# A change to a kernel

A Trainium2 kernel in raw Bass. Each change is traced through the code before it is run; then its result is given, and at the end why.

## The inputs

From the reference program:

~~~python
kernel_name = 'mk_gnn_resnorm_d2_gnn_r8_3ee653'
~~~

The reference program's inputs, by name, type and shape:

~~~text
x: float32 [6250, 64]
src: int32 [200000]
dst: int32 [200000]
edge_type_32: int32 [200000]
edge_weight: float32 [200000]
L0_gnn_weight: float32 [4, 64, 64]
L0_gnn_w_comp: float32 [32, 4]
L0_gnn_bias: float32 [64]
L1_gnn_W: float32 [64, 64]
L1_gnn_b: float32 [64]
~~~

## The kernel

This version passes the check below. Parts that the changes do not touch are left out, as marked.

~~~python
import concourse.bass as bass
from concourse import mybir
from contextlib import ExitStack
N = 6250
E = 200000
D = 64
R = 32
B = 4
P = 128
CH = 8
U = 3
WIN = 44
CHUNKS = -(-E // P)
ITERS = CHUNKS // (CH * U)
TAIL = CHUNKS - ITERS * CH * U
GROUPS = ITERS * U + 1
BLOCKS = -(-CHUNKS // P)
LEFT = CHUNKS - (BLOCKS - 1) * P
TURN = 4
TURNS = -(-BLOCKS // TURN)
STEPS = (ITERS + 1) * U
TILES = -(-N // P)
WB = 107
DEG_WIN = 2 * P
NPAD = TILES * P + max(WIN, WB)
BATCH = 7
BATCHES = TILES // BATCH
HALF = B // 2
EXTRA = -(-N // WIN)
DENSE = U * CH
QUAD = 4
QUADS = CH // QUAD
QUARTERS = U * QUADS
DENSE_CHUNKS = ITERS * DENSE
SPREAD = 7
LANE = P // QUAD
LEAST = 91
BLK = TILES * WB
# ... lines 39 to 44 left out
TURNED_AT = (11, 20, 29, 39, 48, 57)
# ... lines 46 to 53 left out
OPEN = (8, 18, 27, 36, 46, 55)
# ... lines 55 to 58 left out
BANKS = 4
# ... lines 60 to 73 left out
        last = max([e for e in QUOTA if TURNED_AT[e] + 2 <= i], default=0)
# ... lines 75 to 82 left out
    rest = []
# ... lines 84 to 88 left out
UNITS = [unit for step in range(ITERS * U) for unit in VISITS[step]] + LEFT_OVER + REST
BEGUN = [sum(len(VISITS[m]) for m in range(n)) for n in range(ITERS * U + 1)]
# ... lines 91 to 115 left out
LAST = N - (TILES - 1) * P
def gnn_two_layers(nc, x, src, dst, etype, eweight, w0, w_comp, bias0, w1, bias1, out):
    f32 = mybir.dt.float32
    i32 = mybir.dt.int32
# ... lines 120 to 123 left out
    AX = mybir.AxisListType
    table = nc.dram_tensor("x1_table", (TILES * P, D), f32, kind="Internal").ap()
# ... lines 126 to 128 left out
    SRC, DST, TYPE, WEIGHT = range(4)
    COLUMN = {SRC: 0, DST: 1, WEIGHT: 2}
    ctx = ExitStack()
    with ctx:
# ... lines 133 to 136 left out
        def sem(name):
            return ctx.enter_context(nc.semaphore(name))
        ident = sb("ident", [P, P])
        ones = sb("ones", [P, P + 1])
# ... lines 141 to 149 left out
        worst = sb("worst", [P, 2])
        last_offsets = sb("last_offsets", [1, ITERS])
        edges = sb("edges", [P, 3, CHUNKS])
        sources, dests, weights = (edges[:, COLUMN[a], :] for a in (SRC, DST, WEIGHT))
# ... lines 154 to 170 left out
        deg_iota = ones[:, 1:P + 1].bitcast(f16)
# ... lines 172 to 193 left out
        dst_by_group = setup_words(2 * P * CH).bitcast(i32).rearrange("p (h e) -> p h e", h=2)
        key_iota_f = setup_words(2 * KEYS).rearrange("p (v t) -> p v t", t=2)
        key_pairs = setup_words(KEYS).bitcast(f16).rearrange("p (v t) -> p v t", t=2)
        diag = setup_words(4 * P).rearrange("p (d e) -> p d e", d=4)
# ... lines 198 to 204 left out
        first_lanes = setup_words(2 * CH * LANE).rearrange("p (h c l) -> p h c l", h=2, l=LANE)
        first_nodes = setup_words(2 * CH * SPREAD).rearrange("p (h c w) -> p h c w", h=2, w=SPREAD)
# ... lines 207 to 216 left out
        base = first_room[0:1, key_words_at[3] + CHUNKS:key_words_at[3] + CHUNKS + GROUPS]
# ... lines 218 to 220 left out
        not_early = sb("not_early", [1, 1])
        early_flag = sb("early_flag", [1, 1], i32)
        bounds = sb("bounds", [1, 5])
        zero = sb("zero", [P, 1])
# ... lines 225 to 232 left out
        x_nodes = sb("x_nodes", [P, TILES, D])
        room = sb("room", [P, 2 * BLK])
        edge_rows = room[:, 0:3 * BLOCKS * P].rearrange("p (a t e) -> p a t e", a=3, t=BLOCKS)
        blocks_out = room[:, :].rearrange("p (b h w) -> p b h w", b=2, h=TILES)
        h_nodes = room[:, 0:TILES * D].rearrange("p (t f) -> p t f", f=D)
        partials = sb("partials", [P, 2, WB])
        acc_room = sb("acc_room", [P, HALF * NPAD])
        acc0 = acc_room[:, 0:HALF * NPAD].rearrange("p (b n) -> p b n", b=HALF)
# ... lines 241 to 266 left out
        std = sb("std", [P, BATCH])
# ... lines 268 to 272 left out
        turn_ps = [types_ps, coefs_ps]
# ... lines 274 to 285 left out
        node_ps = pb("node_ps", [P, 512])
# ... lines 287 to 289 left out
        window_ps, parts_ps = sums_ps[0], sums_ps[1]
        y_ps = [window_ps, parts_ps]
        deg_keys_ps = sums_ps[2]
        x_loaded = sem("x_loaded")
        params_loaded = sem("params_loaded")
        dst_loaded = sem("dst_loaded")
        consts_ready = sem("consts_ready")
        pool_step = sem("pool_step")
        params_zeroed = sem("params_zeroed")
        diag_ready = sem("diag_ready")
        bases_spread = sem("bases_spread")
        passes_ready = sem("passes_ready")
        start_step = sem("start_step")
        bases_read = sem("bases_read")
        base_ready = sem("base_ready")
        base_again = sem("base_again")
        rows_loaded = {a: sem(f"rows_loaded{a}") for a in (SRC, DST, WEIGHT)}
        rows_are_float = {a: sem(f"rows_are_float{a}") for a in (SRC, DST)}
        types_loaded = [sem(f"types_loaded{r}") for r in range(2)]
        type_step = sem("type_step")
# ... lines 310 to 315 stand in the diff
        idx_ready = sem("idx_ready")
        gathers_begun = sem("gathers_begun")
        counts_reset = sem("counts_reset")
# ... lines 319 to 342 left out
        early_step = sem("early_step")
        early_ready = sem("early_ready")
# ... lines 345 to 351 left out
        firsts_ready = sem("firsts_ready")
        row_counted = sem("row_counted")
        rows_known = sem("rows_known")
        keys_spread = sem("keys_spread")
        window_keys_ready = sem("window_keys_ready")
# ... lines 357 to 390 left out
        deg_iota_ready = sem("deg_iota_ready")
        degs_summed = sem("degs_summed")
        degs_taken = sem("degs_taken")
        y_stored = sem("y_stored")
# ... lines 395 to 409 left out
        START_ITERS = [(i0, min(i0 + 512 // DENSE, ITERS)) for i0 in range(0, ITERS, 512 // DENSE)]
        START_BANKS = [dense_ps[0][:, :], node_ps[:, :], parts_ps[:, :], window_ps[:, 400:512]]
        def slot_is_free(step):
            return step + FREE - (U - 1)
        def load_passes(engine):
            engine.wait_ge(passes_ready, 1)
            return engine.value_load(n_passes[0:1, 0:1], min_val=1, max_val=EXTRA + 1)
        def load_early(engine):
            engine.wait_ge(early_ready, 1)
            return engine.value_load(early_flag[0:1, 0:1], min_val=0, max_val=1)
        def turned_before(h):
# ... lines 421 to 439 stand in the diff
                load_rows(sp, a)
            sp.wait_ge(params_zeroed, 2)
            for j in range(4):
                sp.dma_start(wc_blocks[R * j:R * j + R, j, 0:B], w_comp[:, :]).then_inc(params_loaded, 16)
            for h in range(2):
                sp.dma_start(w0_sb[D * h:D * h + D, :, :], w0[HALF * h:HALF * h + HALF].rearrange("b i o -> i b o")).then_inc(params_loaded, 16)
            sp.dma_start(w1_deg[0:D, 0:D], w1[:, :]).then_inc(params_loaded, 16)
            for h in range(2):
                sp.dma_start(w1_twice[D * h:D * h + D, :], w1[:, :]).then_inc(params_loaded, 16)
# ... lines 449 to 455 stand in the diff
            passes = load_passes(sp)
            early = load_early(sp)
            whole_types = etype[0:ITERS * U * CH * P].rearrange("(i q c e) -> i q c e", q=QUARTERS, c=4, e=P)
            last_types = etype[ITERS * U * CH * P:CHUNKS * P].rearrange("(c e) -> c e", e=P)
# ... lines 460 to 469 left out
            def store_block(b, h):
                done = tiles_done(h)
                sp.wait_ge(chunk_copied, b * DENSE + DENSE + FREE_BANKS)
                sp.dma_start(block_table[bass.ds(b * P, P), done * WB:BLK],
                             blocks_out[:, h % 2, done:TILES, :].rearrange("p h w -> p (h w)")).then_inc(blocks_stored[h % 2], 16)
# ... lines 475 to 492 left out
            with sp.If(early == 1):
# ... lines 494 to 510 left out
                at = BEGUN[-1] + n_early_slots
# ... lines 512 to 516 left out
            with sp.If(early == 0):
                with sp.Fori(0, passes) as k:
                    for i in range(2):
                        load_types(k, i, i)
                    with sp.Fori(0, ITERS // 2 - 1) as m:
                        for r in range(2):
                            load_types(k, m * 2 + (r + 2), r)
                    load_types(k, ITERS - 1, 0)
                    load_last_types(k, 1)
                sp.sem_inc(room_free, 1)
# ... lines 527 to 534 stand in the diff
            nc.gpsimd.memset(ident[:, :], 0.0).then_inc(pool_step, 1)
            pool.wait_ge(pool_step, 2)
            nc.gpsimd.affine_select(out=ident[:, :], in_=ident[:, :], compare_op=ALU.not_equal, fill=1.0, base=0,
                                    pattern=[[-1, P]], channel_multiplier=1).then_inc(consts_ready, 1)
            nc.gpsimd.iota(node_of_deg[:, :], pattern=[[0, 1]], base=0, channel_multiplier=1,
                           allow_small_or_imprecise_dtypes=True).then_inc(row_counted, 1)
            nc.gpsimd.iota(window_row[:, :, :], pattern=[[0, B], [1, WIN]], base=1, channel_multiplier=0,
                           allow_small_or_imprecise_dtypes=True).then_inc(row_counted, 1)
            nc.gpsimd.iota(places[:, 0, 0, :, :], pattern=[[SPREAD, B], [0, WIN]], base=0, channel_multiplier=0,
                           allow_small_or_imprecise_dtypes=True).then_inc(row_counted, 1)
            nc.gpsimd.iota(type_steps, pattern=[[0, 4], [1, R]], base=0, channel_multiplier=0,
                           allow_small_or_imprecise_dtypes=True).then_inc(consts_ready, 1)
            nc.gpsimd.iota(win_iota_sb[:, :], pattern=[[1, WIN]], base=0, channel_multiplier=0,
                           allow_small_or_imprecise_dtypes=True).then_inc(consts_ready, 1)
            nc.gpsimd.iota(win_steps, pattern=[[WIN, EXTRA]], base=WIN, channel_multiplier=0,
                           allow_small_or_imprecise_dtypes=True).then_inc(consts_ready, 1)
# ... lines 551 to 561 stand in the diff
                for j in range(chunks):
# ... lines 563 to 568 stand in the diff
                pool.sem_inc(gathers_begun, 1)
                pool.inc_swdge_sem(rows_gathered, PER_PASS, mode="sub")
# ... lines 571 to 583 stand in the diff
            with pool.Fori(0, passes) as k:
                gather_all(0, k)
            early = load_early(pool)
            def preset(b):
                ts = tiles_of(b)
                pool.wait_ge(x1_normed, b + 1)
                nc.gpsimd.tensor_tensor(h_nodes[:, ts, :], x_nodes[:, ts, :], bias1_bc[:, :].unsqueeze(1).to_broadcast([P, BATCH, D]),
# ... lines 591 to 610 left out
        def _(act):
            load_rows(act, SRC)
            edge = P * CH
            act.dma_start(next_first[:, 0, :], dst[edge:edge + P * edge].rearrange("(g e) -> g e", e=edge)[:, 0:4]).then_inc(nexts_loaded, 16)
            last = GROUPS - 2 - P
            act.dma_start(next_first[0:last, 1, :],
                          dst[(P + 1) * edge:(P + 1 + last) * edge].rearrange("(g e) -> g e", e=edge)[:, 0:4]).then_inc(nexts_loaded, 16)
            act.dma_start(next_first[last:last + 1, 1, 0:1],
# ... lines 619 to 640 stand in the diff
                act.wait_ge(rows_read, step + 1 + FREE)
                act.wait_ge(group_summed, step - 1 + FREE)
                nc.scalar.copy(parts[:, q, :, :], parts_ps[:, 0:QUADS * D].rearrange("p (k f) -> p k f", f=D)).then_inc(part_copied, count)
            def take_root(layer, b):
                act.wait_ge(var_ready, layer * BATCHES + b + 1)
                nc.scalar.activation(std[:, :], var_eps[:, :], ACT.Sqrt).then_inc(std_ready, 1)
# ... lines 647 to 650 left out
            def store_x1(b):
                act.wait_ge(x1_normed, b + 1)
                act.dma_start(table[b * BATCH * P:(b + 1) * BATCH * P, :].rearrange("(t p) f -> p t f", p=P),
                              x_nodes[:, tiles_of(b), :]).then_inc(x1_stored, 16)
            def clear_upper(b):
                act.wait_ge(nodes_out, b + 1)
                cols = slice(b * BATCH * P, (b + 1) * BATCH * P)
                nc.scalar.copy(acc1[D:P, cols], zero[D:P, 0:1].to_broadcast([P - D, BATCH * P])).then_inc(upper_cleared, 1)
            def copy_self(b, part, bank):
                t0, t1 = ((0, 4), (4, BATCH))[part]
# ... lines 661 to 692 left out
            with act.If(early == 1):
                def index(i, s):
                    index_group(rows_read, i * U + s, i * U + s, s, CH, 1)
# ... lines 696 to 709 left out
                for i in range(FIRST_REGULAR, ITERS):
                    turned = TURNED_AT.index(i - 1) if i - 1 in TURNED_AT else None
# ... lines 712 to 750 left out
            with act.If(early == 0):
# ... lines 752 to 765 left out
                with act.Fori(0, passes) as k:
                    step0 = (k + passes) * STEPS
# ... lines 768 to 777 left out
        def _(pe):
            pe.sem_inc(group_summed, FREE)
            pe.sem_inc(rows_read, FREE)
# ... lines 781 to 838 stand in the diff
            early = load_early(pe)
            def look_up_coefs(step, s, chunks, count):
                pe.wait_ge(types_hot, step + 1 + FREE_TYPES)
# ... lines 842 to 913 left out
            def transform(layer, b, bank):
                for t in range(BATCH):
                    cols = slice((b * BATCH + t) * P, (b * BATCH + t + 1) * P)
                    if layer == 0:
                        to = bank[:, t * D:(t + 1) * D]
# ... lines 919 to 923 left out
            def turn_x1(b, part, bank):
                t0, t1 = ((0, 4), (4, BATCH))[part]
# ... lines 926 to 972 left out
            with pe.If(early == 1):
# ... lines 974 to 992 left out
                for i in range(FIRST_REGULAR, ITERS):
                    turns = TURNED_AT.index(i) if i in TURNED_AT else None
                    turned = TURNED_AT.index(i - 1) if i - 1 in TURNED_AT else None
# ... lines 996 to 1054 left out
                bank = dense_ps[len(UNITS) % BANKS]
# ... lines 1056 to 1063 left out
            with pe.If(early == 0):
# ... lines 1065 to 1073 left out
                pe.wait_ge(window_added, passes * STEPS + FREE)
# ... lines 1075 to 1083 left out
                with pe.Fori(0, passes) as k:
# ... lines 1085 to 1087 left out
                    with pe.Fori(0, ITERS) as i:
# ... lines 1089 to 1091 left out
                pe.wait_ge(window_added, passes * 2 * STEPS + FREE)
                for b in range(BATCHES):
                    if b:
                        pe.wait_ge(nodes_read, BATCHES + b)
# ... lines 1096 to 1102 stand in the diff
            dve.wait_ge(params_zeroed, 1)
            for j in range(4):
                nc.vector.memset(wc_blocks[R * j:R * j + R, j, B:B + 1], 1.0)
            nc.vector.memset(deg_columns[:, :], 1.0)
            nc.vector.memset(deg_of_groups[:, :], 0.0)
            nc.vector.memset(zero[:, :], 0.0)
            nc.vector.memset(w1_deg[0:D, D:D + 1], 0.0)
            nc.vector.memset(w1_deg[D:D + 1, 0:D], 0.0)
            nc.vector.memset(w1_deg[D:D + 1, D:D + 1], 1.0).then_inc(params_zeroed, 1)
# ... lines 1112 to 1140 left out
            known_step(nc.vector.scalar_tensor_tensor(node_of_row[:, :], basis_of_row[:, :], -float(LANE), node_of_deg[:, :], ALU.mult, ALU.add))
            whole_parts(basis_of_row[:, :], node_of_row[:, :], SPREAD)
            known_step(nc.vector.scalar_tensor_tensor(node_of_row[:, :], basis_of_row[:, :], -float(SPREAD), node_of_row[:, :], ALU.mult, ALU.add))
            known_step(nc.vector.tensor_scalar(basis_of_row[:, :], basis_of_row[:, :], float(SPREAD), None, ALU.mult))
            row_of = places[:, 0, 0, :, :]
            known_step(nc.vector.tensor_scalar(row_of, row_of, basis_of_row[:, 0:1], None, ALU.is_equal))
            known_step(nc.vector.tensor_tensor(window_row[:, :, :], window_row[:, :, :], row_of, ALU.mult))
            known_step(nc.vector.tensor_scalar(window_row[:, :, :], window_row[:, :, :], -1.0, None, ALU.add))
# ... lines 1149 to 1155 stand in the diff
                nc.vector.tensor_reduce(lo_of[0:n, h, :], of_chunks, AX.X, ALU.min)
                nc.vector.tensor_reduce(hi_of[0:n, h, :], of_chunks, AX.X, ALU.max)
                nc.vector.tensor_copy(first_of[0:n, h, :], of_chunks[:, :, 0]).then_inc(start_step, 1)
            dve.wait_ge(start_step, 3)
            for h in range(2):
                n = P if h == 0 else GROUPS - P
                nc.vector.tensor_reduce(lo[0:n, h:h + 1], lo_of[0:n, h, :], AX.X, ALU.min)
                nc.vector.tensor_reduce(hi[0:n, h:h + 1], hi_of[0:n, h, :], AX.X, ALU.max).then_inc(start_step, 1)
            dve.wait_ge(start_step, 5)
            nc.vector.tensor_tensor(span[:, :], hi[:, :], lo[:, :], ALU.subtract).then_inc(start_step, 1)
            dve.wait_ge(start_step, 6)
            dve.wait_ge(consts_ready, 6)
            for h in range(2):
                nc.vector.tensor_scalar(diag[:, h, :], ident[:, :], lo[:, h:h + 1], None, ALU.mult).then_inc(diag_ready, 1)
                nc.vector.tensor_scalar(diag[:, 2 + h, :], ident[:, :], span[:, h:h + 1], None, ALU.mult).then_inc(diag_ready, 1)
            nc.vector.tensor_copy(first_lanes, first_of[:, :, :].unsqueeze(3).to_broadcast([P, 2, CH, LANE])).then_inc(firsts_ready, 1)
            nc.vector.tensor_copy(first_nodes, first_of[:, :, :].unsqueeze(3).to_broadcast([P, 2, CH, SPREAD])).then_inc(firsts_ready, 1)
# ... lines 1173 to 1210 left out
            whole = GROUPS - 1
# ... lines 1212 to 1219 left out
            nc.vector.tensor_scalar(deg_keys[0:rows, whole:GROUPS], deg_keys_ps[0:rows, whole:GROUPS], node_of_deg[0:rows, 0:1], None,
                                    ALU.add).then_inc(window_keys_ready, 1)
            for b, at in enumerate(TURNED_AT):
                last = nc.vector.tensor_reduce(least_behind[:, b:b + 1], first_base[0:1, (at - 1) * U + 1:GROUPS], AX.X, ALU.min)
            last.then_inc(early_step, 1)
            dve.wait_ge(early_step, 1)
            for b in range(BATCHES - 1):
                nc.vector.tensor_scalar(reached[:, b:b + 1], least_behind[:, b:b + 1], float((b + 1) * BATCH * P), None, ALU.is_lt)
                at = (OPEN[b] - 1) * U
                last = nc.vector.tensor_scalar(reached[:, BATCHES - 1 + b:BATCHES + b], first_base[0:1, at:at + 1],
                                               float((b + 1) * BATCH * P - WB), None, ALU.is_gt)
            last.then_inc(early_step, 1)
            dve.wait_ge(early_step, 2)
            nc.vector.tensor_reduce(not_early[:, :], reached[:, :], AX.X, ALU.add).then_inc(early_step, 1)
            dve.wait_ge(early_step, 3)
# ... lines 1235 to 1270 stand in the diff
            nc.vector.tensor_tensor(wc_rest, wc_blocks[:, :, :], wc_part[0][:, :, :], ALU.subtract).then_inc(wc_step, 1)
            dve.wait_ge(wc_step, 1)
            nc.vector.tensor_copy(wc_part[1][:, :, :], wc_rest).then_inc(wc_ready, 1)
# ... lines 1274 to 1280 stand in the diff
            early = load_early(dve)
            def take_locals():
                nc.vector.tensor_tensor(tail_local[:, :], dests[:, DENSE_CHUNKS:CHUNKS], first_base[:, GROUPS - 1:GROUPS].to_broadcast([P, TAIL]),
                                        ALU.subtract).then_inc(windows_known, 1)
# ... lines 1285 to 1291 stand in the diff
                nc.vector.tensor_tensor(dests[:, DENSE_CHUNKS:CHUNKS], dests[:, DENSE_CHUNKS:CHUNKS], window_ps[:, 508:508 + TAIL],
                                        ALU.subtract).then_inc(chunks_local, 1)
                dve.wait_ge(chunks_local, len(START_ITERS) + 1)
            def take_starts():
                dve.wait_ge(starts_copied, 1)
                nc.vector.tensor_tensor(start_room, starts[0:1, :, :], starts[0:1, :, 0:1].to_broadcast([1, ITERS, DENSE]),
                                        ALU.subtract).then_inc(starts_ready, 1)
                dve.wait_ge(starts_ready, 1)
                nc.vector.tensor_scalar(offsets[:, :, :], start_room, 0.0, float(WB - SPREAD), ALU.max, ALU.min).then_inc(offsets_ready, 1)
            def make_keys(piece):
# ... lines 1302 to 1306 left out
                hi, rest, to_next = key_room[0][:, 0:n, :], key_room[1][:, 0:n, :], key_room[2][:, 0:n, 0:DENSE - 1]
                done = piece * KEY_STEPS
                at = [0]
                def step(instruction):
                    at[0] += 1
                    instruction.then_inc(key_step, 1)
                    dve.wait_ge(key_step, done + at[0])
# ... lines 1314 to 1432 left out
            def first_windows(done):
                whole = (GROUPS - 1) * CH
# ... lines 1435 to 1470 left out
            def end_norm(layer, b):
# ... lines 1472 to 1475 left out
                dve.wait_ge(var_ready, layer * BATCHES + b + 1)
                dve.wait_ge(std_ready, layer * BATCHES + b + 1)
# ... lines 1478 to 1480 left out
                step(nc.vector.scalar_tensor_tensor(rstd[:, :], newton, 1.5, rstd[:, :], ALU.add, ALU.mult), 10)
                if b < BATCHES - 1:
                    step(nc.vector.scalar_tensor_tensor(neg_mean_rstd[:, :], mean[:, :], -1.0, rstd[:, :], ALU.mult, ALU.mult), 11)
                    dve.sem_inc(norm_ready, 1)
                else:
                    step(nc.vector.tensor_tensor(nodes[:, ts, :], nodes[:, ts, :], mean[:, :].unsqueeze(2).to_broadcast([P, BATCH, D]),
                                                 ALU.subtract), 11)
                    nc.vector.tensor_tensor(nodes[:, ts, :], nodes[:, ts, :], rstd[:, :].unsqueeze(2).to_broadcast([P, BATCH, D]),
# ... lines 1489 to 1495 stand in the diff
                ts = tiles_of(b)
                above = acc0[:, 1, b * BATCH * P:b * BATCH * P + BATCH * D].rearrange("p (t f) -> p t f", f=D)
                dve.wait_ge(nodes_out, b + 1)
                nc.vector.tensor_tensor(above, bank[:, 0:BATCH * D].rearrange("p (t f) -> p t f", t=BATCH),
# ... lines 1500 to 1502 left out
                nc.vector.tensor_tensor(x_nodes[:, ts, :], x_nodes[:, ts, :], above, ALU.add).then_inc(x1_step, 1)
                dve.wait_ge(x1_step, 2 * b + 2)
                take_stats(0, b)
            def invert_degs(to, degs, scratch, done):
                nc.vector.tensor_scalar(scratch, degs, 0.0, None, ALU.is_gt)
                nc.vector.tensor_scalar(to, degs, TINY, None, ALU.max).then_inc(deg_step, 1)
                dve.wait_ge(deg_step, done + 1)
                nc.vector.reciprocal(to, to).then_inc(deg_step, 1)
                dve.wait_ge(deg_step, done + 2)
                nc.vector.tensor_tensor(to, to, scratch, ALU.mult).then_inc(deg_step, 1)
                dve.wait_ge(deg_step, done + 3)
            def take_y(b, rows):
                ts = tiles_of(b)
                dve.wait_ge(nodes_out, BATCHES + b + 1)
                nc.vector.tensor_tensor(y_room, rows, inv_deg[:, tiles_of(b)].unsqueeze(2).to_broadcast([P, BATCH, D]), ALU.mult).then_inc(nodes_read, 1)
# ... lines 1518 to 1522 left out
            with dve.If(early == 1):
# ... lines 1524 to 1548 left out
                def find_tiles():
# ... lines 1550 to 1556 left out
                    rows, whole = CH * SPREAD, ITERS * U
# ... lines 1558 to 1753 left out
~~~

## The check

Each version is built for the chip and then run in the instruction-level simulator with its race detector on. The run must end, and the outputs must be finite and agree with the reference within bounds. A version can fail by a data race, a semaphore race, a deadlock, NaN or inf, wrong values, a read of memory that it has not written, or a refusal by the build. The simulator fills memory that was never written with NaN and refuses most reads of bytes that still belong to an earlier tile.

## Change 1, to the kernel above

~~~diff
--- before.py
+++ after.py
@@ -310,6 +310,8 @@
         wc_step = sem("wc_step")
         wc_ready = sem("wc_ready")
         sources_ready = sem("sources_ready")
+        first_rows_loaded = sem("first_rows_loaded")
+        weights_ready = sem("weights_ready")
         acc_zeroed = sem("acc_zeroed")
         rows_turned = sem("rows_turned")
         edges_ready = sem("edges_ready")
@@ -421,19 +423,26 @@
             return sum(at < h for at in TURNED_AT)
         def tiles_of(b):
             return slice(b * BATCH, (b + 1) * BATCH)
+        def even(n):
+            return [(0, n - n % 16), (n - n % 16, n)]
         def load_rows(queue, a):
             to = edge_rows[:, COLUMN[a], :, :] if a == WEIGHT else edge_rows[:, COLUMN[a], :, :].bitcast(i32)
             rows = edge_arrays[a].rearrange("(c e) -> c e", e=P)
             whole = (BLOCKS - 1) * P
-            queue.dma_start(to[:, 0:BLOCKS - 1, :], rows[0:whole, :].rearrange("(t p) e -> p t e", p=P)).then_inc(rows_loaded[a], 16)
+            cuts = (0, TURN, BLOCKS - 1) if a == SRC else (0, BLOCKS - 1)
+            for t0, t1 in zip(cuts, cuts[1:]):
+                loaded = first_rows_loaded if (a, t0) == (SRC, 0) else rows_loaded[a]
+                queue.dma_start(to[:, t0:t1, :], rows[t0 * P:t1 * P, :].rearrange("(t p) e -> p t e", p=P)).then_inc(loaded, 16)
             queue.wait_ge(room_zeroed, 1)
-            queue.dma_start(to[0:LEFT, BLOCKS - 1, :], rows[whole:CHUNKS, :]).then_inc(rows_loaded[a], 16)
+            for p0, p1 in even(LEFT):
+                queue.dma_start(to[p0:p1, BLOCKS - 1, :], rows[whole + p0:whole + p1, :]).then_inc(rows_loaded[a], 16)
         @block.sync
         def _(sp):
             sp.dma_start(dst_by_group[:, 0, :], dst[0:P * P * CH].rearrange("(g e) -> g e", g=P)).then_inc(dst_loaded, 16)
             rest = GROUPS - 1 - P
-            sp.dma_start(dst_by_group[0:rest, 1, :],
-                         dst[P * P * CH:(GROUPS - 1) * P * CH].rearrange("(g e) -> g e", g=rest)).then_inc(dst_loaded, 16)
+            of_rest = dst[P * P * CH:(GROUPS - 1) * P * CH].rearrange("(g e) -> g e", g=rest)
+            for p0, p1 in even(rest):
+                sp.dma_start(dst_by_group[p0:p1, 1, :], of_rest[p0:p1, :]).then_inc(dst_loaded, 16)
             sp.dma_start(dst_by_group[rest:rest + 1, 1, :],
                          dst[(CHUNKS - CH) * P:CHUNKS * P].rearrange("(g e) -> g e", g=1)).then_inc(dst_loaded, 16)
             for a in (DST, WEIGHT):
@@ -449,7 +458,8 @@
             sp.dma_start(bias0_bc[:, :], bias0.rearrange("(a o) -> a o", a=1).to_broadcast([P, D])).then_inc(params_loaded, 16)
             sp.dma_start(bias1_bc[:, :], bias1.rearrange("(a o) -> a o", a=1).to_broadcast([P, D])).then_inc(params_loaded, 16)
             sp.dma_start(x_nodes[:, 0:TILES - 1, :], x[0:(TILES - 1) * P, :].rearrange("(t p) f -> p t f", p=P)).then_inc(x_loaded, 16)
-            sp.dma_start(x_nodes[0:LAST, TILES - 1, :], x[(TILES - 1) * P:N, :]).then_inc(x_loaded, 16)
+            for p0, p1 in even(LAST):
+                sp.dma_start(x_nodes[p0:p1, TILES - 1, :], x[(TILES - 1) * P + p0:(TILES - 1) * P + p1, :]).then_inc(x_loaded, 16)
             for r in range(2):
                 sp.sem_inc(blocks_stored[r], 16)
                 sp.sem_inc(partials_stored[r], 16 * FIRST_PARTIAL[r])
@@ -527,8 +537,9 @@
             sp.wait_ge(y_normed, BATCHES)
             sp.dma_start(out[(BATCHES - 1) * BATCH * P:(TILES - 1) * P, :].rearrange("(t p) f -> p t f", p=P),
                          h_nodes[:, (BATCHES - 1) * BATCH:TILES - 1, :]).then_inc(y_stored, 16)
-            sp.dma_start(out[(TILES - 1) * P:N, :], h_nodes[0:LAST, TILES - 1, :]).then_inc(y_stored, 16)
-            sp.wait_ge(y_stored, 16 * (BATCHES + 1))
+            for p0, p1 in even(LAST):
+                sp.dma_start(out[(TILES - 1) * P + p0:(TILES - 1) * P + p1, :], h_nodes[p0:p1, TILES - 1, :]).then_inc(y_stored, 16)
+            sp.wait_ge(y_stored, 16 * (BATCHES + 2))
         @block.gpsimd
         def _(pool):
             nc.gpsimd.memset(ones[:, 0:P], 1.0).then_inc(pool_step, 1)
@@ -551,11 +562,6 @@
             nc.gpsimd.memset(gathered_rows[:, :, :, D:D + 1], 1.0).then_inc(consts_ready, 1)
             nc.gpsimd.iota(key_iota_f, pattern=[[1, KEYS], [0, 2]], base=0, channel_multiplier=0,
                            allow_small_or_imprecise_dtypes=True).then_inc(consts_ready, 1)
-            nc.gpsimd.memset(acc0[:, :, :], 0.0).then_inc(acc_zeroed, 1)
-            pool.wait_ge(bases_spread, 1)
-            nc.gpsimd.iota(deg_iota, pattern=[[1, DEG_WIN]], base=0, channel_multiplier=0,
-                           allow_small_or_imprecise_dtypes=True).then_inc(deg_iota_ready, 1)
-            passes = load_passes(pool)
             def gather_group(step, s, chunks, rows):
                 pool.wait_ge(idx_ready, step + 1)
                 pool.sem_inc(gathers_begun, 1)
@@ -563,6 +569,12 @@
                     pool.indirect_dma_start(gathered_rows[:, s, j, 0:D], None, rows,
                                             bass.IndirectOffsetOnAxis(ap=idx[:, s, j:j + 1], axis=0)
                                             ).then_inc(rows_gathered[s], 16)
+            for s in range(U):
+                gather_group(s, s, CH, x[:, :])
+            pool.wait_ge(bases_spread, 1)
+            nc.gpsimd.iota(deg_iota, pattern=[[1, DEG_WIN]], base=0, channel_multiplier=0,
+                           allow_small_or_imprecise_dtypes=True).then_inc(deg_iota_ready, 1)
+            passes = load_passes(pool)
             pool.sem_inc(counts_reset, 1)
             def reset_counts(kk):
                 pool.wait_ge(group_summed, kk * STEPS + FREE)
@@ -571,13 +583,17 @@
                 pool.drain().then_inc(counts_reset, 1)
             def gather_all(layer, k):
                 step0 = (k + passes if layer else k) * STEPS
+                rows = table[:, :] if layer else x[:, :]
                 if layer:
                     reset_counts(k + passes)
+                    for s in range(U):
+                        gather_group(step0 + s, s, CH, rows)
                 else:
                     with pool.If(k > 0):
                         reset_counts(k)
-                rows = table[:, :] if layer else x[:, :]
-                with pool.Fori(0, ITERS) as i:
+                        for s in range(U):
+                            gather_group(step0 + s, s, CH, rows)
+                with pool.Fori(1, ITERS) as i:
                     for s in range(U):
                         gather_group(step0 + i * U + s, s, CH, rows)
                 gather_group(step0 + ITERS * U, 0, TAIL, rows)
@@ -619,22 +635,40 @@
                           dst[(GROUPS - 1) * edge:(GROUPS - 1) * edge + 1].rearrange("(g e) -> g e", e=1)).then_inc(nexts_loaded, 16)
             act.dma_start(next_first[last + 1:last + 2, 1, 0:1],
                           dst[CHUNKS * P - 1:CHUNKS * P].rearrange("(g e) -> g e", e=1)).then_inc(nexts_loaded, 16)
-            act.wait_ge(params_zeroed, 2)
-            nc.scalar.activation(std[:, 0:1], zero[:, :], ACT.Sqrt)
-            act.wait_ge(rows_loaded[SRC], 32)
             rows = edge_rows[:, SRC, :, :]
-            nc.scalar.copy(rows[:, 0:BLOCKS - 1, :], rows[:, 0:BLOCKS - 1, :].bitcast(i32)).then_inc(rows_are_float[SRC], 1)
-            nc.scalar.copy(rows[0:LEFT, BLOCKS - 1, :], rows[0:LEFT, BLOCKS - 1, :].bitcast(i32)).then_inc(rows_are_float[SRC], 1)
-            for m, t in enumerate(range(0, BLOCKS, TURN)):
+            def take_sources(m):
+                t = m * TURN
                 n = min(TURN * P, CHUNKS - t * P)
                 act.wait_ge(rows_turned, m + 1)
                 nc.scalar.copy(sources[:, t * P:t * P + n], turn_ps[m % 2][:, 0:n]).then_inc(sources_ready, 1)
-            act.wait_ge(sources_ready, TURNS)
             def index_group(done, step, g, s, chunks, count):
                 act.wait_ge(done, slot_is_free(step))
                 nc.scalar.copy(idx[:, s, 0:chunks], sources[:, bass.ds(g * CH, chunks)]).then_inc(idx_ready, count)
+            act.wait_ge(first_rows_loaded, 16)
+            nc.scalar.copy(rows[:, 0:TURN, :], rows[:, 0:TURN, :].bitcast(i32)).then_inc(rows_are_float[SRC], 1)
+            take_sources(0)
+            act.wait_ge(sources_ready, 1)
             for s in range(U):
                 index_group(rows_read, s, s, s, CH, 1)
+            act.wait_ge(rows_loaded[SRC], 48)
+            nc.scalar.copy(rows[:, TURN:BLOCKS - 1, :], rows[:, TURN:BLOCKS - 1, :].bitcast(i32)).then_inc(rows_are_float[SRC], 1)
+            nc.scalar.copy(rows[0:LEFT, BLOCKS - 1, :], rows[0:LEFT, BLOCKS - 1, :].bitcast(i32)).then_inc(rows_are_float[SRC], 1)
+            act.wait_ge(rows_loaded[DST], 48)
+            rows = edge_rows[:, COLUMN[DST], :, :]
+            nc.scalar.copy(rows[:, 0:BLOCKS - 1, :], rows[:, 0:BLOCKS - 1, :].bitcast(i32)).then_inc(rows_are_float[DST], 1)
+            nc.scalar.copy(rows[0:LEFT, BLOCKS - 1, :], rows[0:LEFT, BLOCKS - 1, :].bitcast(i32)).then_inc(rows_are_float[DST], 1)
+            for m in range(1, TURNS):
+                take_sources(m)
+            act.wait_ge(sources_ready, TURNS)
+            act.wait_ge(params_zeroed, 2)
+            nc.scalar.activation(std[:, 0:1], zero[:, :], ACT.Sqrt)
+            for h in range(HALF):
+                last = nc.scalar.copy(acc0[:, h, :], zero[:, 0:1].to_broadcast([P, NPAD]))
+            last.then_inc(acc_zeroed, 1)
+            for m, t in enumerate(range(0, BLOCKS, TURN)):
+                n = min(TURN * P, CHUNKS - t * P)
+                act.wait_ge(rows_turned, 2 * TURNS + m + 1)
+                nc.scalar.copy(weights[:, t * P:t * P + n], turn_ps[m % 2][:, 0:n]).then_inc(weights_ready, 1)
             passes = load_passes(act)
             early = load_early(act)
             def copy_part(step, q, count):
@@ -781,58 +815,60 @@
             pe.sem_inc(dense_summed, FREE_HOTS)
             pe.sem_inc(block_applied, FIRST_APPLIED)
             pe.wait_ge(consts_ready, 6)
-            turned = 0
-            for a in (SRC, DST, WEIGHT):
-                if a == WEIGHT:
-                    pe.wait_ge(rows_loaded[a], 32)
-                else:
-                    pe.wait_ge(rows_are_float[a], 2)
-                for t0 in range(0, BLOCKS, TURN):
-                    if a == SRC and turned >= 2:
-                        pe.wait_ge(sources_ready, turned - 1)
-                    elif turned > TURNS + 1:
-                        pe.wait_ge(edges_ready, turned - TURNS - 1)
-                    for t in range(t0, min(t0 + TURN, BLOCKS)):
-                        n = min(P, CHUNKS - t * P)
-                        last = nc.tensor.transpose(turn_ps[turned % 2][:, (t - t0) * P:(t - t0) * P + n],
-                                                   edge_rows[0:n, COLUMN[a], t, :], ident[0:n, 0:n])
+            def turn_rows(a, banks):
+                for m in banks:
+                    n = (SRC, DST, WEIGHT).index(a) * TURNS + m
+                    if n >= 2 * TURNS + 2:
+                        pe.wait_ge(weights_ready, n - 2 * TURNS - 1)
+                    elif n >= TURNS + 2:
+                        pe.wait_ge(edges_ready, n - TURNS - 1)
+                    elif n >= 2:
+                        pe.wait_ge(sources_ready, n - 1)
+                    for t in range(m * TURN, min(m * TURN + TURN, BLOCKS)):
+                        rows = min(P, CHUNKS - t * P)
+                        at = t % TURN * P
+                        last = nc.tensor.transpose(turn_ps[n % 2][:, at:at + rows], edge_rows[0:rows, COLUMN[a], t, :], ident[0:rows, 0:rows])
                     last.then_inc(rows_turned, 1)
-                    turned += 1
-                if a == SRC:
-                    pe.wait_ge(diag_ready, 4)
-                    for h in range(2):
-                        n = P if h == 0 else GROUPS - P
-                        nc.tensor.matmul(node_ps[:, P * h:P * h + n], ones[:, 0:P], diag[:, h, 0:n], start=True, stop=True)
-                        last = nc.tensor.matmul(node_ps[:, 256 + P * h:256 + P * h + n], ones[:, 0:P], diag[:, 2 + h, 0:n],
-                                                start=True, stop=True)
-                    pe.wait_ge(firsts_ready, 3)
-                    for h in range(2):
-                        last = nc.tensor.matmul(node_ps[:, 452:453], ones[:, 0:P], worst[:, h:h + 1], start=(h == 0), stop=(h == 1))
-                    last.then_inc(bases_spread, 1)
-                    for h in range(2):
-                        n = P if h == 0 else GROUPS - 1 - P
-                        at = P * h
-                        for k in range(QUADS):
-                            firsts = first_lanes[0:n, h, QUAD * k:QUAD * k + QUAD, :].rearrange("p c l -> p (c l)")
-                            nc.tensor.matmul(window_ps[:, k * GROUPS + at:k * GROUPS + at + n], firsts, ident[0:n, 0:n], start=True, stop=True)
-                        firsts = first_nodes[0:n, h, :, :].rearrange("p c w -> p (c w)")
-                        nc.tensor.matmul(deg_keys_ps[0:CH * SPREAD, at:at + n], firsts, ident[0:n, 0:n], start=True, stop=True)
-                    n, at = GROUPS - P, GROUPS - 1
-                    nc.tensor.matmul(window_ps[0:TAIL * LANE, at:at + 1], first_lanes[0:n, 1, CH - TAIL:CH, :].rearrange("p c l -> p (c l)"),
-                                     ident[0:n, n - 1:n], start=True, stop=True)
-                    nc.tensor.matmul(deg_keys_ps[0:TAIL * SPREAD, at:at + 1], first_nodes[0:n, 1, CH - TAIL:CH, :].rearrange("p c w -> p (c w)"),
-                                     ident[0:n, n - 1:n], start=True, stop=True).then_inc(keys_spread, 1)
-                    pe.wait_ge(sources_ready, TURNS)
-                if a == DST:
-                    pe.wait_ge(edges_ready, TURNS)
-                    pe.wait_ge(bases_read, 1)
-                    pe.wait_ge(window_keys_ready, 1)
-                    for bank, (i0, i1) in zip(START_BANKS, START_ITERS):
-                        nc.tensor.matmul(bank[:, 0:(i1 - i0) * DENSE], ident[:, 0:1].to_broadcast([P, P]),
-                                         dests[:, i0 * DENSE:i1 * DENSE], start=True, stop=True).then_inc(starts_spread, 1)
-                    nc.tensor.matmul(window_ps[:, 508:508 + TAIL], ident[:, 0:1].to_broadcast([P, P]),
-                                     dests[:, DENSE_CHUNKS:CHUNKS], start=True, stop=True).then_inc(starts_spread, 1)
-            pe.wait_ge(edges_ready, 2 * TURNS)
+            pe.wait_ge(rows_are_float[SRC], 1)
+            turn_rows(SRC, range(1))
+            pe.wait_ge(diag_ready, 4)
+            for h in range(2):
+                n = P if h == 0 else GROUPS - P
+                nc.tensor.matmul(node_ps[:, P * h:P * h + n], ones[:, 0:P], diag[:, h, 0:n], start=True, stop=True)
+                last = nc.tensor.matmul(node_ps[:, 256 + P * h:256 + P * h + n], ones[:, 0:P], diag[:, 2 + h, 0:n],
+                                        start=True, stop=True)
+            pe.wait_ge(firsts_ready, 3)
+            for h in range(2):
+                last = nc.tensor.matmul(node_ps[:, 452:453], ones[:, 0:P], worst[:, h:h + 1], start=(h == 0), stop=(h == 1))
+            last.then_inc(bases_spread, 1)
+            for h in range(2):
+                n = P if h == 0 else GROUPS - 1 - P
+                at = P * h
+                for k in range(QUADS):
+                    firsts = first_lanes[0:n, h, QUAD * k:QUAD * k + QUAD, :].rearrange("p c l -> p (c l)")
+                    nc.tensor.matmul(window_ps[:, k * GROUPS + at:k * GROUPS + at + n], firsts, ident[0:n, 0:n], start=True, stop=True)
+                firsts = first_nodes[0:n, h, :, :].rearrange("p c w -> p (c w)")
+                nc.tensor.matmul(deg_keys_ps[0:CH * SPREAD, at:at + n], firsts, ident[0:n, 0:n], start=True, stop=True)
+            n, at = GROUPS - P, GROUPS - 1
+            nc.tensor.matmul(window_ps[0:TAIL * LANE, at:at + 1], first_lanes[0:n, 1, CH - TAIL:CH, :].rearrange("p c l -> p (c l)"),
+                             ident[0:n, n - 1:n], start=True, stop=True)
+            nc.tensor.matmul(deg_keys_ps[0:TAIL * SPREAD, at:at + 1], first_nodes[0:n, 1, CH - TAIL:CH, :].rearrange("p c w -> p (c w)"),
+                             ident[0:n, n - 1:n], start=True, stop=True).then_inc(keys_spread, 1)
+            pe.wait_ge(rows_are_float[SRC], 3)
+            turn_rows(SRC, range(1, TURNS))
+            pe.wait_ge(rows_are_float[DST], 2)
+            turn_rows(DST, range(TURNS))
+            pe.wait_ge(rows_loaded[WEIGHT], 48)
+            turn_rows(WEIGHT, range(TURNS))
+            pe.wait_ge(edges_ready, TURNS)
+            pe.wait_ge(bases_read, 1)
+            pe.wait_ge(window_keys_ready, 1)
+            for bank, (i0, i1) in zip(START_BANKS, START_ITERS):
+                nc.tensor.matmul(bank[:, 0:(i1 - i0) * DENSE], ident[:, 0:1].to_broadcast([P, P]),
+                                 dests[:, i0 * DENSE:i1 * DENSE], start=True, stop=True).then_inc(starts_spread, 1)
+            nc.tensor.matmul(window_ps[:, 508:508 + TAIL], ident[:, 0:1].to_broadcast([P, P]),
+                             dests[:, DENSE_CHUNKS:CHUNKS], start=True, stop=True).then_inc(starts_spread, 1)
+            pe.wait_ge(weights_ready, TURNS)
             pe.wait_ge(wc_ready, 3)
             pe.wait_ge(params_loaded, 16 * N_PARAMS)
             passes = load_passes(pe)
@@ -1096,7 +1132,6 @@
                     transform(1, b, sums_ps[0])
         @block.vector
         def _(dve):
-            nc.vector.memset(room[:, 3 * BLOCKS * P:2 * BLK], 0.0)
             nc.vector.memset(edge_rows[:, :, BLOCKS - 1, :], 0.0).then_inc(room_zeroed, 1)
             nc.vector.memset(x_nodes[:, TILES - 1, :], 0.0)
             nc.vector.memset(wc_blocks[:, :, :], 0.0).then_inc(params_zeroed, 1)
@@ -1149,7 +1184,8 @@
             known_step(nc.vector.tensor_copy(span[:, 0:1], node_of_deg[:, :]))
             whole_parts(span[:, 1:2], node_of_deg[:, :], SPREAD)
             known_step(nc.vector.scalar_tensor_tensor(node_of_deg[:, :], span[:, 1:2], -float(SPREAD), span[:, 0:1], ALU.mult, ALU.add))
-            dve.wait_ge(dst_loaded, 48)
+            nc.vector.memset(room[:, 3 * BLOCKS * P:2 * BLK], 0.0)
+            dve.wait_ge(dst_loaded, 64)
             for h in range(2):
                 n = P if h == 0 else GROUPS - P
                 of_chunks = dst_by_group[0:n, h, :].rearrange("p (c e) -> p c e", e=P)
@@ -1235,36 +1271,27 @@
             nc.vector.tensor_tensor(not_early[:, :], not_early[:, :], n_further[0:1, :], ALU.add).then_inc(early_step, 1)
             dve.wait_ge(early_step, 4)
             nc.vector.tensor_tensor(not_early[:, :], not_early[:, :], bounds[:, 4:5], ALU.add).then_inc(early_step, 1)
-            for a in (DST,):
-                dve.wait_ge(rows_loaded[a], 32)
-                rows = edge_rows[:, COLUMN[a], :, :]
-                nc.vector.tensor_copy(rows[:, 0:BLOCKS - 1, :], rows[:, 0:BLOCKS - 1, :].bitcast(i32)).then_inc(rows_are_float[a], 1)
-                nc.vector.tensor_copy(rows[0:LEFT, BLOCKS - 1, :], rows[0:LEFT, BLOCKS - 1, :].bitcast(i32)).then_inc(rows_are_float[a], 1)
-            turned = TURNS
-            for a in (DST, WEIGHT):
-                for t in range(0, BLOCKS, TURN):
-                    n = min(TURN * P, CHUNKS - t * P)
-                    dve.wait_ge(rows_turned, turned + 1)
-                    nc.vector.tensor_copy(edges[:, COLUMN[a], t * P:t * P + n], turn_ps[turned % 2][:, 0:n]).then_inc(edges_ready, 1)
-                    turned += 1
-                if a == DST:
-                    dve.wait_ge(edges_ready, TURNS)
-                    of_iters = dests[0:1, 0:DENSE_CHUNKS].rearrange("p (i c) -> p i c", c=DENSE)
-                    nc.vector.tensor_tensor(last_offsets[:, :], of_iters[:, :, DENSE - 1], of_iters[:, :, 0], ALU.subtract).then_inc(early_step, 1)
-                    dve.wait_ge(early_step, 6)
-                    nc.vector.tensor_reduce(bounds[:, 0:1], last_offsets[:, :], AX.X, ALU.max)
-                    nc.vector.tensor_reduce(bounds[:, 1:2], last_offsets[:, :], AX.X, ALU.min).then_inc(early_step, 1)
-                    dve.wait_ge(early_step, 7)
-                    nc.vector.tensor_scalar(bounds[:, 2:3], bounds[:, 0:1], float(WB - SPREAD), None, ALU.is_gt)
-                    nc.vector.tensor_scalar(bounds[:, 3:4], bounds[:, 1:2], float(LEAST - SPREAD), None, ALU.is_lt).then_inc(early_step, 1)
-                    dve.wait_ge(early_step, 8)
-                    nc.vector.tensor_tensor(bounds[:, 2:3], bounds[:, 2:3], bounds[:, 3:4], ALU.add).then_inc(early_step, 1)
-                    dve.wait_ge(early_step, 9)
-                    nc.vector.tensor_tensor(not_early[:, :], not_early[:, :], bounds[:, 2:3], ALU.add).then_inc(early_step, 1)
-                    dve.wait_ge(early_step, 10)
-                    nc.vector.tensor_scalar(not_early[:, :], not_early[:, :], 0.0, None, ALU.is_gt).then_inc(early_step, 1)
-                    dve.wait_ge(early_step, 11)
-                    nc.vector.tensor_scalar(early_flag[:, :], not_early[:, :], -1.0, 1.0, ALU.mult, ALU.add).then_inc(early_ready, 1)
+            for m, t in enumerate(range(0, BLOCKS, TURN)):
+                n = min(TURN * P, CHUNKS - t * P)
+                dve.wait_ge(rows_turned, TURNS + m + 1)
+                nc.vector.tensor_copy(dests[:, t * P:t * P + n], turn_ps[(TURNS + m) % 2][:, 0:n]).then_inc(edges_ready, 1)
+            dve.wait_ge(edges_ready, TURNS)
+            of_iters = dests[0:1, 0:DENSE_CHUNKS].rearrange("p (i c) -> p i c", c=DENSE)
+            nc.vector.tensor_tensor(last_offsets[:, :], of_iters[:, :, DENSE - 1], of_iters[:, :, 0], ALU.subtract).then_inc(early_step, 1)
+            dve.wait_ge(early_step, 6)
+            nc.vector.tensor_reduce(bounds[:, 0:1], last_offsets[:, :], AX.X, ALU.max)
+            nc.vector.tensor_reduce(bounds[:, 1:2], last_offsets[:, :], AX.X, ALU.min).then_inc(early_step, 1)
+            dve.wait_ge(early_step, 7)
+            nc.vector.tensor_scalar(bounds[:, 2:3], bounds[:, 0:1], float(WB - SPREAD), None, ALU.is_gt)
+            nc.vector.tensor_scalar(bounds[:, 3:4], bounds[:, 1:2], float(LEAST - SPREAD), None, ALU.is_lt).then_inc(early_step, 1)
+            dve.wait_ge(early_step, 8)
+            nc.vector.tensor_tensor(bounds[:, 2:3], bounds[:, 2:3], bounds[:, 3:4], ALU.add).then_inc(early_step, 1)
+            dve.wait_ge(early_step, 9)
+            nc.vector.tensor_tensor(not_early[:, :], not_early[:, :], bounds[:, 2:3], ALU.add).then_inc(early_step, 1)
+            dve.wait_ge(early_step, 10)
+            nc.vector.tensor_scalar(not_early[:, :], not_early[:, :], 0.0, None, ALU.is_gt).then_inc(early_step, 1)
+            dve.wait_ge(early_step, 11)
+            nc.vector.tensor_scalar(early_flag[:, :], not_early[:, :], -1.0, 1.0, ALU.mult, ALU.add).then_inc(early_ready, 1)
             dve.wait_ge(params_loaded, 16 * N_PARAMS)
             nc.vector.tensor_copy(wc_part[0][:, :, :], wc_blocks[:, :, :]).then_inc(wc_ready, 1)
             dve.wait_ge(wc_ready, 1)
@@ -1274,7 +1301,7 @@
             dve.wait_ge(wc_ready, 2)
             nc.vector.tensor_tensor(wc_part[2][:, :, :], wc_rest, wc_part[1][:, :, :], ALU.subtract).then_inc(wc_ready, 1)
             nc.vector.tensor_scalar(neg_bias0[:, :], bias0_bc[:, :], -1.0, None, ALU.mult).then_inc(bias_ready, 1)
-            dve.wait_ge(edges_ready, 2 * TURNS)
+            dve.wait_ge(weights_ready, TURNS)
             dve.wait_ge(bias_ready, 1)
             dve.wait_ge(acc_zeroed, 1)
             passes = load_passes(dve)
@@ -1285,7 +1312,7 @@
                 nc.vector.tensor_copy(base_int[:, :], first_base[0:1, :]).then_inc(windows_known, 1)
                 for n, (bank, (i0, i1)) in enumerate(zip(START_BANKS, START_ITERS)):
                     cols = slice(i0 * DENSE, i1 * DENSE)
-                    dve.wait_ge(starts_spread, n + 1)
+                    dve.wait_ge(starts_spread, n + 1 if n < len(START_ITERS) - 1 else n + 2)
                     nc.vector.tensor_tensor(dests[:, cols], dests[:, cols], bank[:, 0:(i1 - i0) * DENSE], ALU.subtract).then_inc(chunks_local, 1)
                 dve.wait_ge(windows_known, 2)
                 dve.wait_ge(starts_spread, len(START_ITERS) + 1)
@@ -1489,7 +1516,7 @@
                                             ALU.mult).then_inc(normed[layer], 1)
             def add_bias(b):
                 ts = tiles_of(b)
-                dve.wait_ge(x_loaded, 32)
+                dve.wait_ge(x_loaded, 48)
                 nc.vector.tensor_tensor(x_nodes[:, ts, :], x_nodes[:, ts, :], bias0_bc[:, :].unsqueeze(1).to_broadcast([P, BATCH, D]),
                                         ALU.add).then_inc(x1_step, 1)
             def take_x1(b, bank):
~~~

### Trace

1. Hunks in diff order.
 - Two semaphores are added: `first_rows_loaded` and `weights_ready`.
 - `load_rows` splits its DMAs; `dst_by_group` loads, the last `x_nodes` tile and the last output tile are split by `even`.
 - Pool drops the `acc0` memset, gathers three groups before `bases_spread`, and loops `Fori(1, ITERS)`.
 - ACT converts the SRC rows in two parts, converts DST, zeroes `acc0` and copies `weights` out of `turn_ps`.
 - PE reorders the transposes through `turn_rows`.
 - DVE moves the memset of the room tail, drops the DST conversion and the weight copies, and changes the waits on `dst_loaded`, `weights_ready`, `starts_spread` and `x_loaded`.

2. Constants. CHUNKS=1563, ITERS=65, TAIL=3, GROUPS=196, BLOCKS=13, LEFT=27, TURNS=4, TILES=49, LAST=106, BATCHES=7, NPAD=6379.

3. Do the split DMAs match their waits?
 - `even(27)` gives 0:16 and 16:27. For SRC the cuts are (0,4,12): 16 on `first_rows_loaded`, then 16+32=48 on `rows_loaded[SRC]`. DST and WEIGHT each reach 16+32=48. All printed waits are 48.
 - `rest`=67 splits into 0:64 and 64:67, so `dst_loaded` totals 16+32+16=64, the value waited for.
 - `x_loaded` totals 16+32=48.
 - `y_stored`: the old total was 16·8, the new one 16·9 = 16·(BATCHES+2).
 
 Each wait is for a full total, so the Trainium skill's DMA warning about partial counts on a shared semaphore does not bite. `first_rows_loaded` counts one DMA alone. Other waits on these semaphores in left-out lines cannot be read.

4. First gathers: is there a cycle? Pool waits `idx_ready` 1 to 3 before waiting `bases_spread`. ACT needs `first_rows_loaded` 16 (its own DMA, issued before its `room_zeroed` wait), converts blocks 0:4, and increments `rows_are_float[SRC]` to 1. PE waits `consts_ready` 6 and that 1, then runs `turn_rows(SRC, range(1))`. The printed Pool increments of `consts_ready` (affine_select, type_steps, win_iota, win_steps, gathered_rows, key_iota_f) make six, all before the first gather. ACT then copies columns 0:512 of `sources`, waits `sources_ready` 1, and casts chunks 0:24. `index_group` waits `rows_read` ≥ step+FREE-2, at most FREE, which `pe.sem_inc(rows_read, FREE)` supplies. No cycle.

5. Gather counts. At k=0 in layer 0, groups 0..2 come from the prologue, `Fori(1, ITERS)` gives steps 3..194, and the tail is step 195. A middle trip i=32 uses steps 96..98. For k>0 the `If` resets counts and gathers steps step0+0..2 first; layer 1 does likewise. Totals per pass are unchanged, so the PER_PASS subtraction still fits. `counts_reset` is incremented later than before but waits on nothing except the gathers, which need only ACT and the first transpose.

6. Does a gather overwrite bytes in setup use? It writes `gathered_rows[..., 0:D]`, while the ones sit in D:D+1. Whether setup words alias that tensor is in left-out lines; nothing printed shows it.

7. `turn_rows` with banks n%2.
 - SRC n=0 and n=1 need no wait; n=2 and n=3 wait `sources_ready` 1 and 2.
 - DST n=4 and n=5 wait `sources_ready` 3 and 4, the drains of n=2 and n=3. n=6 and n=7 wait `edges_ready` 1 and 2, the drains of n=4 and n=5.
 - WEIGHT n=8 and n=9 wait `edges_ready` 3 and 4; n=10 and n=11 wait `weights_ready` 1 and 2.
 
 Readers use the same parity: ACT m%2, DVE (4+m)%2, ACT weights m%2. Every reuse follows the drain two back, so no PSUM bank is written while read. The last block puts 27 columns at offset 0, and n=27 is copied.

8. Does DST conversion on ACT race with PE, or with a DMA? ACT waits `rows_loaded[DST]` 48 and PE waits `rows_are_float[DST]` 2. The second SRC conversion touches blocks 4:12 and 12, while PE at that time may read blocks 0:4 only; later blocks wait for 3. Disjoint, then ordered.

9. Cycle check over PE, ACT and DVE. PE emits `bases_spread` and `keys_spread` before its wait for `rows_are_float[SRC]` 3, and DVE's printed setup can proceed to the `rows_turned` 5 wait. ACT's sources need `rows_turned` 2..4, which PE delivers without DVE. DST turns need DVE drains, which need `rows_turned` 5..8. WEIGHT turns need ACT, which waits for `params_zeroed` 2 and `rows_turned` 9..12. All waits point backwards. Waits inside 1173–1210 are left out.

10. `acc0` on ACT. `zero` is memset by DVE before the second `params_zeroed` increment, and ACT waits 2. The two copies are [128, 6379], SBUF to SBUF on ScalarE, legal. The increment rides the second copy; the Trainium skill calls the ScalarE queue strict FIFO, and DVE waits `acc_zeroed` 1 before its main phase. `acc_zeroed` has exactly one increment, as before.

11. Moved memset of room 4992:10486. Readiness used to ride on `room_zeroed`; who needs those bytes? `edge_rows` ends at 3·13·128=4992, so the edge DMAs do not touch it. `blocks_out` and `h_nodes` are used in the main phase, after `load_early`, whose `early_ready` DVE increments far behind the memset. An alias of setup tensors with the tail cannot be settled from the printed lines, though the DMA into `dst_by_group` was never ordered against the old memset, which argues against one.

12. `starts_spread`. Banks are `dense_ps[0]`, `node_ps`, `parts_ps` and `window_ps`. START_ITERS has four entries (0:21, 21:42, 42:63, 63:65). The fourth result lies in `window_ps` 400:448 and the tail matmul writes 508:511 of that same bank. With a wait of 4, a DVE read could collide with the fifth matmul. The new expression gives n=3 → 5, after both writes. For n=0..2 the banks differ from those still being written. DVE changes only `dests` columns already spread, while PE reads later ones.

13. Before those matmuls PE still waits `edges_ready` 4, `bases_read` and `window_keys_ready`. `weights_ready` 4 then guards PE's later use of the turn banks and DVE's use of `weights`. The `early_step` counts 6 to 11 are untouched.

14. Weighing. No printed line leaves a count short, a bank shared or bytes unwritten. The riskiest new access is DVE's read of `window_ps` beside the tail matmul, closed by `n + 1 if n < len(START_ITERS) - 1 else n + 2`. The remaining risk is in left-out aliases and waits. The forecast is that the version passes.

Verdict before the run: it passes the check (chance of passing: 84 in 100).

### Result

The version passed the check. It also gave the right result on a Trainium2 chip.

## Why change 1 passed

A near version failed with a semaphore race:

~~~text
SemaphoreRace: Activation (I-2322) waits for semaphore $113 rows_loaded0 >= 16, which can be met by Activation (I-2312) (incremented it to 16) and also by Activation (I-2316) (incremented it to 64): on hardware the wait may pass after either.
~~~

From that version to this one:

~~~diff
--- before.py
+++ after.py
@@ -311,4 +311,5 @@
         wc_ready = sem("wc_ready")
         sources_ready = sem("sources_ready")
+        first_rows_loaded = sem("first_rows_loaded")
         weights_ready = sem("weights_ready")
         acc_zeroed = sem("acc_zeroed")
@@ -431,5 +432,6 @@
             cuts = (0, TURN, BLOCKS - 1) if a == SRC else (0, BLOCKS - 1)
             for t0, t1 in zip(cuts, cuts[1:]):
-                queue.dma_start(to[:, t0:t1, :], rows[t0 * P:t1 * P, :].rearrange("(t p) e -> p t e", p=P)).then_inc(rows_loaded[a], 16)
+                loaded = first_rows_loaded if (a, t0) == (SRC, 0) else rows_loaded[a]
+                queue.dma_start(to[:, t0:t1, :], rows[t0 * P:t1 * P, :].rearrange("(t p) e -> p t e", p=P)).then_inc(loaded, 16)
             queue.wait_ge(room_zeroed, 1)
             for p0, p1 in even(LEFT):
@@ -643,5 +645,5 @@
                 act.wait_ge(done, slot_is_free(step))
                 nc.scalar.copy(idx[:, s, 0:chunks], sources[:, bass.ds(g * CH, chunks)]).then_inc(idx_ready, count)
-            act.wait_ge(rows_loaded[SRC], 16)
+            act.wait_ge(first_rows_loaded, 16)
             nc.scalar.copy(rows[:, 0:TURN, :], rows[:, 0:TURN, :].bitcast(i32)).then_inc(rows_are_float[SRC], 1)
             take_sources(0)
@@ -649,5 +651,5 @@
             for s in range(U):
                 index_group(rows_read, s, s, s, CH, 1)
-            act.wait_ge(rows_loaded[SRC], 64)
+            act.wait_ge(rows_loaded[SRC], 48)
             nc.scalar.copy(rows[:, TURN:BLOCKS - 1, :], rows[:, TURN:BLOCKS - 1, :].bitcast(i32)).then_inc(rows_are_float[SRC], 1)
             nc.scalar.copy(rows[0:LEFT, BLOCKS - 1, :], rows[0:LEFT, BLOCKS - 1, :].bitcast(i32)).then_inc(rows_are_float[SRC], 1)
@@ -1311,5 +1313,5 @@
                 for n, (bank, (i0, i1)) in enumerate(zip(START_BANKS, START_ITERS)):
                     cols = slice(i0 * DENSE, i1 * DENSE)
-                    dve.wait_ge(starts_spread, n + 1)
+                    dve.wait_ge(starts_spread, n + 1 if n < len(START_ITERS) - 1 else n + 2)
                     nc.vector.tensor_tensor(dests[:, cols], dests[:, cols], bank[:, 0:(i1 - i0) * DENSE], ALU.subtract).then_inc(chunks_local, 1)
                 dve.wait_ge(windows_known, 2)
~~~

The easiest place to break was the split SRC load. ACT now converts blocks 0 to 3 while the other SRC DMAs may still be in flight, so a partial wait on one shared semaphore would prove nothing about which DMA landed. The line `loaded = first_rows_loaded if (a, t0) == (SRC, 0) else rows_loaded[a]` gives the first DMA its own count. `act.wait_ge(first_rows_loaded, 16)` is then its full total, and `act.wait_ge(rows_loaded[SRC], 48)` is the full total of the other three.

The near version waited `rows_loaded[SRC]` for 16 and later for 64. Its message shows the 16 wait met by I-2312, which brought the count to 16, and also by I-2316, which brought it to 64: four DMAs shared one count. The rule comes from the message, and the Trainium skill's DMA page agrees: one semaphore per in-flight slot, since increments of two DMAs mix.

The near version also waited `n + 1` on `starts_spread`. The fourth start bank and the tail matmul both write `window_ps`, so the present `n + 2` keeps DVE's read behind PE's last write there. The message does not name that pair, so its failure is not run.

The trace in hindsight. The forecast was right. Step 3 decided it: `first_rows_loaded` counts one DMA alone and the remaining SRC loads total 48. Step 12 closed the second place, the `window_ps` read beside the tail matmul. Step 14 ranked that read as riskiest, while the near run met the load semaphore first.

Two sentences of the trace are false, though neither changes the verdict. Step 9 says that PE delivers `rows_turned` 2 to 4 without DVE, but PE first passes `pe.wait_ge(diag_ready, 4)` and `pe.wait_ge(firsts_ready, 3)`; the printed DVE increments of both stand before DVE's first printed `rows_turned` wait, so no cycle follows. Step 5 says that `counts_reset` waits on nothing except the gathers, but its increment also stands behind `pool.wait_ge(bases_spread, 1)` and `load_passes(pool)`, as it did before the change. Recounted: 16+32 for SRC, DST, WEIGHT and `x_loaded`, 64 for `dst_loaded`, 16·9 for `y_stored`, 4992 for the edge rows.

Steps 6, 9 and 11 left aliases and waits in left-out lines open; the pass settles them for the simulator, and the right result on the chip agrees.

To carry over. To carry over: when one DMA is split so that a consumer can start on its first part, check that the early wait has a semaphore counting that part alone and that later waits equal the full total of what their semaphore counts, unless the increments that a wait does not count are ordered after that wait or after the increments it counts. When a PSUM bank takes a second write, in the same quadrant and by another engine than the reader's, after the one being read, check that the reader waits for both or that the second write waits for the reader.
